# A change to a kernel

A Trainium2 kernel in raw Bass. Each change is traced through the code before it is run; then its result is given, and at the end why.

## The inputs

From the reference program:

~~~python
kernel_name = 'mk_vit_tower_d2_tok_img256_r4_4433f8'
~~~

The reference program's inputs, by name, type and shape:

~~~text
x: float32 [64, 64, 64, 3]
L0_tok_fc0_w: float32 [3, 32]
L0_tok_fc0_b: float32 [32]
L0_tok_sw0: float32 [32, 32, 20, 20]
L0_tok_cw0: float32 [32, 32]
L0_tok_cb0: float32 [32]
L0_tok_sw1: float32 [32, 32, 20, 20]
L0_tok_cw1: float32 [32, 32]
L0_tok_cb1: float32 [32]
L0_tok_sw2: float32 [32, 32, 20, 20]
L0_tok_cw2: float32 [32, 32]
L0_tok_cb2: float32 [32]
L0_tok_sw3: float32 [32, 32, 20, 20]
L0_tok_cw3: float32 [32, 32]
L0_tok_cb3: float32 [32]
L0_tok_fc1_w: float32 [32, 64]
L0_tok_fc1_b: float32 [64]
L0_tok_fc2_w: float32 [64, 1]
L0_tok_fc2_b: float32 [1]
L0_attn_Wq: float32 [64, 64]
L0_attn_Wk: float32 [64, 64]
L0_attn_Wv: float32 [64, 64]
L0_attn_Wm: float32 [64, 64]
L0_attn_W1: float32 [128, 128]
L0_attn_W2: float32 [128, 64]
L0_attn_g1: float32 [64]
L0_attn_b1: float32 [64]
L0_attn_g2: float32 [64]
L0_attn_b2: float32 [64]
L0_ffn_router_w: float32 [32, 64]
L0_ffn_router_b: float32 [32]
L0_ffn_W1: float32 [32, 64, 16]
L0_ffn_b1: float32 [32, 16]
L0_ffn_W2: float32 [32, 16, 64]
L0_ffn_b2: float32 [32, 64]
L1_attn_Wq: float32 [512, 64]
L1_attn_Wk: float32 [64, 64]
L1_attn_Wv: float32 [64, 64]
L1_attn_Wo: float32 [64, 512]
L1_ffn_W1: float32 [64, 256]
L1_ffn_b1: float32 [256]
L1_ffn_Wg: float32 [256, 8]
L1_ffn_bg: float32 [8]
L1_ffn_Wd: float32 [8, 256, 64]
L1_ffn_bd: float32 [8, 64]
~~~

## The kernel

This version passes the check below. Parts that the changes do not touch are left out, as marked.

~~~python
from contextlib import ExitStack
import numpy as np
import concourse.bass as bass
from concourse import mybir
F32 = mybir.dt.float32
ALU = mybir.AluOpType
ACT = mybir.ActivationFunctionType
AX = mybir.AxisListType
IMAGES, HEIGHT, WIDTH = 64, 64, 64
CH = 32
MODES = 20
LAYERS = 4
HID = 64
J = 4
QUARTERS = 4
QIMG = IMAGES // QUARTERS
GROUPS = QIMG // 4
PIX = HEIGHT * WIDTH
UNITS = 8
KYQ = MODES // 4
KXM = MODES // 2
TURN_KYQ = 3
TURNS = -(-KYQ // TURN_KYQ)
ROW_USES = 6
PACK = 3
PACK_K = PACK * 2 * MODES
PACKS = ((0, 0, 0, 3), (3, 0, 3, 3), (5, PACK * WIDTH, 6, 2))
WIDE = 96
BANKS = 4
def tower_stages():
    for g in range(GROUPS):
        yield 0, "coord_rows", g, 0
    for n in range(GROUPS // 2):
        yield 0, "coord_spec", n, 0
    for kyq in range(KYQ):
        for p in range(2):
            yield 0, "lift", kyq, p
    for layer in range(LAYERS):
        last = layer == LAYERS - 1
        for kyq in range(KYQ):
            yield layer, "mix", kyq, 0
            yield layer, "mix", kyq, 1
        for part in range(TURNS):
            yield layer, "turn", 0, part
        for kyq in range(KYQ):
            yield layer, "cols", 0, kyq
        yield layer, "part", 0, 0
        for g in range(GROUPS):
            for u in range(UNITS):
                if u + 1 < UNITS:
                    yield layer, "part", g, u + 1
                if g + 1 < GROUPS and 1 <= u <= TURNS:
                    yield layer, "turn", g + 1, u - 1
                yield layer, "z", g, u
                if g + 1 < GROUPS and u >= 6:
                    for kyq in ((0, 1, 2), (3, 4))[u - 6]:
                        yield layer, "cols", g + 1, kyq
                if last:
                    if u == 5:
                        yield layer, "fc2", g, 0
                    if u == 1 and g >= 1:
                        yield layer, "fc2", g - 1, 1
                    if u >= 1:
                        yield layer, "fc1", g, u - 1
                    continue
                if g >= 1 and u < 2:
                    yield layer, "pix", g - 1, UNITS - 2 + u
                if g >= 1 and u == 2:
                    for n in range(ROW_USES):
                        yield layer, "rows", g - 1, n
                if u >= 2:
                    yield layer, "pix", g, u - 2
                if g >= 1 and u == 4:
                    yield layer, "spec", g - 1, 0
                    yield layer, "spec", g - 1, 1
            if last:
                yield layer, "fc1", g, UNITS - 1
            if g + 1 < GROUPS:
                yield layer, "part", g + 1, 0
        if last:
            yield layer, "fc2", GROUPS - 1, 1
        else:
            g = GROUPS - 1
            yield layer, "pix", g, UNITS - 2
            yield layer, "pix", g, UNITS - 1
            for n in range(ROW_USES):
                yield layer, "rows", g, n
            yield layer, "spec", g, 0
            yield layer, "spec", g, 1
def in_ring(stage):
    return stage[1] not in ("z", "fc1")
RING_USES = sum(in_ring(s) for s in tower_stages())
Z_UNITS = LAYERS * GROUPS * UNITS
HEAD_UNITS = GROUPS * UNITS
assert RING_USES % BANKS == 0
def ring_counts():
    at, out = 0, {}
    for s in tower_stages():
        at += in_ring(s)
        out[s] = at
    return out
AFTER = ring_counts()
def fourier_tables():
    t64 = 2 * np.pi / 64
    w = np.arange(64)
    rows = np.zeros((2, 64, 2, 2, MODES))
    for p in range(2):
        for h1 in range(2):
            sign = (-1.0) ** (p * h1)
            a = t64 * np.outer(w, np.arange(MODES))
            rows[h1, :, p, 0, :] = sign * np.cos(a)
            rows[h1, :, p, 1, :] = -sign * np.sin(a)
    spec = np.zeros((32, 4, 2, 2, 4, KXM, 2))
    for b in range(4):
# ... lines 115 to 120 left out
    cols = np.zeros((128, TURN_KYQ, 32, 2, 2))
# ... lines 122 to 130 left out
    for ky in range(MODES):
        c = (1.0 if ky == 0 else 2.0) / 64
        for row in range(PACK):
            for to in (row, PACK + row - 1)[:1 if row == 0 else 2]:
                pix[row, 0, ky, to] = c * np.cos(t64 * ky * w)
                pix[row, 1, ky, to] = -c * np.sin(t64 * ky * w)
    f = np.float32
    wide = ((0, 0), (0, 0), (0, WIDE - 80))
    return {"rows": np.pad(rows.reshape(128, 1, 80), wide).reshape(128, WIDE).astype(f),
            "spec": np.pad(spec.reshape(128, 4, 80), wide).reshape(128, 4 * WIDE).astype(f),
            "cols": cols.reshape(128, TURN_KYQ * 128).astype(f), "pix": pix.reshape(PACK_K, (PACK + 2) * WIDTH).astype(f)}
def tower(nc, ctx, d, tok):
    def sb(name, shape):
        return ctx.enter_context(nc.sbuf_tensor(name, shape, F32))
    def sem(name):
        return ctx.enter_context(nc.semaphore(name))
    X = sb("X", [128, GROUPS, 32, 2 * WIDTH])
    W = sb("W", [128, 2, KYQ * 2 * KXM * CH])
    XT = sb("XT", [128, 32, 128])
    XP = sb("XP", [128, GROUPS, J, 128])
    T = sb("T", [128, 80 * CH])
    S = sb("S", [128, KYQ, 2, QIMG, KXM, 2])
    G = sb("G", [128, QIMG, KYQ, 2 * MODES])
    GT = sb("GT", [128, TURNS, 4, 4, CH])
    UP = sb("UP", [128, 128, MODES])
    UT = sb("UT", [PACK_K, 2, len(PACKS), 128])
    Y = sb("Y", [128, 2, 512])
    rows_c, spec_c = sb("rows_c", [128, WIDE]), sb("spec_c", [128, 2, 2, WIDE])
    cols_c, pix_c = sb("cols_c", [128, TURN_KYQ, 128]), sb("pix_c", [PACK_K, (PACK + 2) * WIDTH])
    ident = sb("ident", [128, 128])
    conv_w = sb("conv_w", [128, LAYERS, 128])
    conv_b = sb("conv_b", [128, LAYERS])
    lift_w = sb("lift_w", [MODES * J, KYQ, 128])
    lift_t = sb("lift_t", [128, 16])
    conv0_w = sb("conv0_w", [16, 128])
    fc1_w, fc1_b = sb("fc1_w", [128, 2, 128]), sb("fc1_b", [128, 1])
    fc2_w, fc2_b = sb("fc2_w", [128, 2, 32]), sb("fc2_b", [128, 1])
    H = XT[:, :, :].rearrange("p a b -> p (a b)").rearrange("p (s n) -> p s n", s=8)
    T0 = T[:, 0:GROUPS * J * 80].rearrange("p (g n j) -> p g n j", g=GROUPS, j=J)
    T3 = T[:, :].rearrange("p (n c) -> p n c", c=CH)
    G_flat = G[:, :, :, :].rearrange("p i q n -> p (i q n)")
    SC = G_flat[0:MODES * J, 0:2 * GROUPS * 80].rearrange("p (r n) -> p r n", r=2)
    S4 = S[:, :, :, :, :, :].rearrange("p q r i m c -> p q r (i m c)")
    UP_flat = UP[:, :, :].rearrange("p n k -> p (n k)")
    XT_flat = XT[:, :, :].rearrange("p a b -> p (a b)")
    z_banks = [ctx.enter_context(nc.psum_tensor(f"z_bank{i}", [128, 512], F32)) for i in range(2)]
    h_banks = [ctx.enter_context(nc.psum_tensor(f"h_bank{i}", [128, 512], F32)) for i in range(2)]
    ring = [ctx.enter_context(nc.psum_tensor(f"ring{i}", [128, 512], F32)) for i in range(BANKS)]
    consts_in, coords_in = sem("consts_in"), sem("coords_in")
    planes_in = [sem(f"planes_in{g}") for g in range(GROUPS)]
    weights_in = [sem("weights_in0"), sem("weights_in1")]
    cleared, ident_made = sem("cleared"), sem("ident_made")
    conv0_filled, conv0_made = sem("conv0_filled"), sem("conv0_made")
    ring_filled, ring_emptied = sem("ring_filled"), sem("ring_emptied")
    z_filled, z_emptied = sem("z_filled"), sem("z_emptied")
    h_filled, h_emptied = sem("h_filled"), sem("h_emptied")
    small_begun = sem("small_begun")
    mixed, coords_used, features_used = sem("mixed"), sem("coords_used"), sem("features_used")
    y_stored, y_free = sem("y_stored"), sem("y_free")
    const_loads = [(rows_c[:, :], d["rows"]), (spec_c[:, :, :, :], d["spec"].rearrange("p (a b n) -> p a b n", a=2, b=2)),
                   (cols_c[:, :, :], d["cols"].rearrange("p (k n) -> p k n", k=TURN_KYQ)),
                   (pix_c[:, :], d["pix"]),
                   (conv_w[:, :, :], d["conv_w"]), (conv_b[:, :], d["conv_b"]),
                   (lift_w[:, :, :], d["lift_w"].rearrange("p (q n) -> p q n", q=KYQ)), (lift_t[:, :], d["lift_t"]),
                   (fc1_w[:, :, :], d["fc1_w"]), (fc1_b[:, :], d["fc1_b"]),
                   (fc2_w[:, :, :], d["fc2_w"]), (fc2_b[:, :], d["fc2_b"])]
    Y_STORES = 4
    Y_USES = HEAD_UNITS // 4
    block = ctx.enter_context(nc.Block())
    @block.sync
    def _(sp):
        for dst, src in const_loads:
            sp.dma_start(dst, src).then_inc(consts_in, 16)
        with sp.Fori(0, QUARTERS) as q:
            sp.wait_ge(coords_used, q + 1)
            sp.dma_start(XP[:, :, :, :], d["x_pix"][bass.ds(q, 1), :, :].rearrange("a p (g j m) -> (a p) g j m", g=GROUPS, j=J)) \
              .then_inc(coords_in, 16)
            for layer in range(LAYERS):
                sp.wait_ge(mixed, q * LAYERS + layer + 1)
                sp.dma_start(W[:, layer % 2, :], d["spec_w"][layer, :, :]).then_inc(weights_in[layer % 2], 16)
                if layer == 1:
                    for g in range(GROUPS):
                        sp.wait_ge(features_used, q * GROUPS + g + 1)
                        src = d["x_planes"][bass.ds(q, 1), g, :, :]
                        sp.dma_start(X[0:16, g, :, :], src.rearrange("a p (r w) -> (a p) r w", r=32)) \
                          .then_inc(planes_in[g], 16)
    @block.gpsimd
    def _(pool):
        pool.memset(GT[:, :, :, :, :], 0.0).then_inc(cleared, 1)
        pool.memset(ident[:, :], 0.0).then_inc(ident_made, 1)
        pool.wait_ge(ident_made, 1)
        pool.affine_select(out=ident[:, :], in_=ident[:, :], compare_op=ALU.not_equal, fill=1.0,
                           base=0, pattern=[[-1, 128]], channel_multiplier=1).then_inc(ident_made, 1)
        for slots, count in ((ring_emptied, BANKS), (z_emptied, 2), (h_emptied, 2), (mixed, 2),
                             (coords_used, 1), (features_used, GROUPS), (y_free, 2)):
            pool.sem_inc(slots, count)
        with pool.Fori(0, QUARTERS) as q:
            for n in range(Y_USES):
                g, v = n // 2, n % 2
                pool.wait_ge(ring_emptied, q * RING_USES + BANKS + AFTER[(LAYERS - 1, "fc2", g, v)])
                for c in range(Y_STORES):
                    u = 4 * v + c
                    dst = tok[bass.ds(q * QIMG + 4 * g, 4), :].rearrange("b (h n) -> b h n", h=2)
                    pool.dma_start(dst[:, :, 256 * u:256 * u + 256],
                                   Y[32 * c:32 * c + 4, n % 2, :].rearrange("b (h n) -> b h n", h=2)).then_inc(y_stored, 16)
                pool.wait_ge(y_stored, (q * Y_USES + n + 1) * (16 * Y_STORES))
                pool.sem_inc(y_free, 1)
    @block.tensor
    def _(pe):
        pe.wait_ge(consts_in, 16 * len(const_loads))
        pe.wait_ge(ident_made, 2)
        pe.wait_ge(cleared, 1)
        pe.matmul(z_banks[0][0:16, 0:128], lift_t[:, :], conv_w[:, 0, :], start=True, stop=True).then_inc(conv0_filled, 1)
        pe.wait_ge(conv0_made, 1)
        with pe.Fori(0, QUARTERS) as q:
            z_at = h_at = 0
            for stage in tower_stages():
                layer, kind, a, b = stage
                used = AFTER[stage]
                bank = ring[(used - 1) % BANKS]
                def claim():
                    pe.wait_ge(ring_emptied, q * RING_USES + used)
                def copied(*key):
                    pe.wait_ge(ring_emptied, q * RING_USES + BANKS + AFTER[key])
                if kind == "coord_rows":
# ... lines 256 to 258 left out
                    for j in range(J):
                        mm = pe.matmul(bank[:, 80 * j:80 * j + WIDE], XP[:, a, j, :], rows_c[:, :], start=True, stop=True)
                    mm.then_inc(ring_filled, 1)
                elif kind == "coord_spec":
# ... lines 263 to 279 left out
                elif kind == "mix":
# ... lines 281 to 288 left out
                    for m in range(KXM):
                        at = ((a * 2 + b) * KXM + m) * CH
                        for j in range(4):
                            rows = slice(32 * j, 32 * j + 32)
                            mm = pe.matmul(bank[rows, 32 * m:32 * m + 32], W[rows, layer % 2, at:at + CH],
                                           S[rows, a, b, :, m, :], start=True, stop=True)
                    mm.then_inc(ring_filled, 1)
                elif kind == "turn":
                    if a == 0 and b == 0:
                        copied(layer, "mix", KYQ - 1, 1)
                    claim()
                    pe.sem_inc(small_begun, 1)
                    for k in range(4):
                        src = G[:, 4 * a + k, TURN_KYQ * b:min(KYQ, TURN_KYQ * b + TURN_KYQ), :].rearrange("p q n -> p (q n)")
                        mm = pe.transpose(bank[0:src.shape[1], 128 * k:128 * k + 128], src, ident[:, :])
                        if a == 0 and b == 0 and k == 0:
                            mm.then_inc(mixed, 1)
                    mm.then_inc(ring_filled, 1)
                elif kind == "cols":
                    copied(layer, "turn", a, b // TURN_KYQ)
                    claim()
                    for j in range(4):
                        mm = pe.matmul(bank[:, 128 * j:128 * j + 128], GT[:, b // TURN_KYQ, j, :, :], cols_c[:, b % TURN_KYQ, :], start=True, stop=True)
                    mm.then_inc(ring_filled, 1)
                elif kind == "part":
                    if b == 0:
                        copied(layer, "cols", a, KYQ - 1)
                    claim()
                    for k, (row, _, _, _) in enumerate(PACKS):
                        at = 2 * MODES * (8 * b + row)
                        mm = pe.transpose(bank[0:PACK_K, 128 * k:128 * k + 128], UP_flat[:, at:at + PACK_K], ident[:, :])
                    mm.then_inc(ring_filled, 1)
                elif kind == "z":
                    copied(layer, "part", a, b)
                    if b == 0 and layer == 0:
                        pe.wait_ge(planes_in[a], q * 16 + 16)
                    pe.wait_ge(z_emptied, q * Z_UNITS + z_at + 1)
                    zb = z_banks[z_at % 2]
                    src = X[:, a, 4 * b:4 * b + 4, :]
                    if layer == 0:
                        pe.matmul(zb[:, :], conv0_w[:, :], src[0:16], start=True, stop=False)
                    else:
                        pe.matmul(zb[:, :], conv_w[:, layer, :], src, start=True, stop=False)
                    for k, (_, col, row, n) in enumerate(PACKS):
                        mm = pe.matmul(zb[:, WIDTH * row:WIDTH * (row + n)], UT[:, b % 2, k, :], pix_c[:, col:col + WIDTH * n],
                                       start=False, stop=(k == 2))
                    mm.then_inc(z_filled, 1)
                    z_at += 1
                elif kind == "pix":
                    pe.wait_ge(z_emptied, q * Z_UNITS + 2 + (layer * GROUPS + a) * UNITS + b + 1)
                    claim()
                    for k in range(4):
                        mm = pe.transpose(bank[:, 128 * k:128 * k + 128], X[:, a, 4 * b + k, :], ident[:, :])
                    mm.then_inc(ring_filled, 1)
                elif kind == "rows":
                    if b == 0:
                        copied(layer, "pix", a, UNITS - 1)
                    claim()
                    for i in range(min(6, CH - 6 * b)):
                        lhs = XT_flat[:, 6 * b + i::CH]
                        mm = pe.matmul(bank[:, 80 * i:80 * i + WIDE], lhs, rows_c[:, :], start=True, stop=True)
                    mm.then_inc(ring_filled, 1)
                elif kind == "spec":
                    if b == 0:
                        copied(layer, "rows", a, ROW_USES - 1)
                    claim()
                    for kyq in range(KYQ):
                        for r in range(2):
                            at = (b * 2 + r) * MODES * CH + kyq * 4 * CH
                            lhs = T[:, at:at + 4 * CH]
                            mm = pe.matmul(bank[:, 80 * kyq:80 * kyq + WIDE], lhs, spec_c[:, b, r, :],
                                           start=(r == 0), stop=(r == 1))
                    mm.then_inc(ring_filled, 1)
                elif kind == "fc1":
                    pe.wait_ge(z_emptied, q * Z_UNITS + 2 + (layer * GROUPS + a) * UNITS + b + 1)
                    for pair in range(2):
                        pe.wait_ge(h_emptied, q * (2 * HEAD_UNITS) + h_at + 1)
                        mm = pe.matmul(h_banks[pair][:, :], fc1_w[:, pair, :], X[:, a, 4 * b:4 * b + 4, :],
                                       start=True, stop=True)
                        mm.then_inc(h_filled, 1)
                        h_at += 1
                elif kind == "fc2":
                    pe.wait_ge(h_emptied, q * (2 * HEAD_UNITS) + 2 + 2 * (a * UNITS + 4 * b + 4))
                    claim()
                    for pair in range(2):
                        for c in range(4):
                            mm = pe.matmul(bank[32 * c:32 * c + 32, :], fc2_w[:, pair, :], H[:, 2 * c + pair, :],
                                           start=(pair == 0), stop=(pair == 1))
                            if b == 1 and pair == 0 and c == 0:
                                mm.then_inc(features_used, 1)
                    mm.then_inc(ring_filled, 1)
    @block.scalar
    def _(act):
        act.wait_ge(consts_in, 16 * len(const_loads))
        with act.Fori(0, QUARTERS) as q:
            z_at = h_at = 0
            for layer, kind, a, b in tower_stages():
                if kind == "z":
                    act.wait_ge(z_filled, q * Z_UNITS + z_at + 1)
                    act.activation(X[:, a, 4 * b:4 * b + 4, :], z_banks[z_at % 2][:, :].rearrange("p (r w) -> p r w", r=4),
                                   ACT.Gelu, bias=conv_b[:, layer:layer + 1]).then_inc(z_emptied, 1)
                    z_at += 1
                elif kind == "fc1":
                    for pair in range(2):
                        act.wait_ge(h_filled, q * (2 * HEAD_UNITS) + h_at + 1)
                        act.activation(H[:, h_at % 8, :], h_banks[pair][:, :], ACT.Gelu,
                                       bias=fc1_b[:, 0:1]).then_inc(h_emptied, 1)
                        h_at += 1
    @block.vector
    def _(dve):
        dve.wait_ge(conv0_filled, 1)
        dve.tensor_copy(conv0_w[:, :], z_banks[0][0:16, 0:128]).then_inc(conv0_made, 1)
        dve.wait_ge(consts_in, 16 * len(const_loads))
        dve.wait_ge(cleared, 1)
        with dve.Fori(0, QUARTERS) as q:
            y_at = 0
            for stage in tower_stages():
                layer, kind, a, b = stage
                if not in_ring(stage):
                    continue
                bank = ring[(AFTER[stage] - 1) % BANKS]
                dve.wait_ge(ring_filled, q * RING_USES + AFTER[stage])
                if kind == "coord_rows":
                    copy = dve.tensor_copy(T0[:, a, :, :].rearrange("p n j -> p j n"), bank[:, 0:320].rearrange("p (j n) -> p j n", j=J))
                elif kind == "coord_spec":
                    dst = SC[:, :, 160 * a:160 * a + 160].rearrange("p r (g n) -> p g r n", g=2)
                    copy = dve.tensor_copy(dst, bank[0:MODES * J, 0:320].rearrange("p (g r n) -> p g r n", g=2, r=2))
                elif kind == "lift":
                    copy = dve.tensor_copy(S4[:, a, b, :], bank[:, 0:320])
                elif kind == "mix":
                    dst = G[:, :, a, 20 * b:20 * b + 20].rearrange("p i (m c) -> p i m c", c=2)
                    copy = dve.tensor_copy(dst, bank[:, 0:320].rearrange("p (m i c) -> p i m c", m=KXM, c=2))
                elif kind == "turn":
                    rows = 2 * MODES * min(TURN_KYQ, KYQ - TURN_KYQ * b)
                    copy = dve.tensor_copy(GT[0:rows, b, :, :, :].rearrange("p j k o -> p k j o"),
                                           bank[0:rows, :].rearrange("p (k j o) -> p k j o", k=4, j=4))
                elif kind == "cols":
                    copy = dve.tensor_copy(UP[:, :, 4 * b:4 * b + 4].rearrange("p n j -> p j n"),
                                           bank[:, :].rearrange("p (j n) -> p j n", j=4))
                elif kind == "part":
                    copy = dve.tensor_copy(UT[:, b % 2, :, :], bank[0:PACK_K, 0:384].rearrange("p (k n) -> p k n", k=3))
                elif kind == "pix":
                    copy = dve.tensor_copy(XT[:, 4 * b:4 * b + 4, :], bank[:, :].rearrange("p (r n) -> p r n", r=4))
                elif kind == "rows":
                    n = min(6, CH - 6 * b)
                    copy = dve.tensor_copy(T3[:, :, 6 * b:6 * b + n].rearrange("p n c -> p c n"),
                                           bank[:, 0:80 * n].rearrange("p (c n) -> p c n", n=80))
                elif kind == "spec":
                    dst = S4.rearrange("p q r (g n) -> p g r q n", g=GROUPS)[:, a, b, :, :]
                    copy = dve.tensor_copy(dst, bank[:, 0:400].rearrange("p (q n) -> p q n", q=KYQ))
                else:
                    dve.wait_ge(y_free, q * Y_USES + y_at + 1)
                    copy = dve.tensor_scalar(Y[:, y_at % 2, :].rearrange("p (h r w) -> p r h w", h=2, w=WIDTH),
                                             bank[:, :].rearrange("p (r h w) -> p r h w", r=4, h=2),
                                             fc2_b[:, 0:1], None, ALU.add)
                    y_at += 1
                copy.then_inc(ring_emptied, 1)
TILES = IMAGES * HEIGHT // 128 // QUARTERS
STREAMS = 2
TS = TILES // STREAMS
NT = TS * 128
C = WIDTH
EXPERTS, EHID = 32, 16
HEADS = 8
FHID, FEXPERTS = 256, 8
LN_EPS = 1e-5
ATT_EPS = 1e-6
NORMS = 6
D_BANKS, A_BANKS = 2, 2
ACT_TAKES = ("xT", "msgT", "catT", "up", "routeT", "hiddenT", "attnT", "q4", "v4", "ffnT", "ffn1")
NO_BANK = ("norm", "scale", "pick", "soft", "gates", "result")
NORM_BEFORE = {"xT": 1, "catT": 2, "routeT": 4, "attnT": 5, "ffnT": 6}
def first_half():
    for kind, a in (("norm", 0), ("scale", 0), ("xT", 0), ("qT", 0), ("kv", 0), ("outer", 0), ("outer", 1), ("msg", 0), ("msg", 1),
                    ("msgT", 0), ("merge", 0), ("scale", 1), ("catT", 0), ("up", 0), ("down", 0), ("scale", 2),
                    ("norm", 3), ("scale", 3), ("routeT", 0), ("route", 0), ("pick", 0)):
        yield kind, a
    for t in range(TS + 1):
        if t < TS:
            yield "hidden", t
        if t >= 1:
            yield "hiddenT", t - 1
    yield "pickT", 0
    yield "expert", 0
def second_half():
    for kind, n in (("norm", 1), ("scale", 1), ("attnT", 1), ("k4", 1), ("q4", 4), ("v4", 1)):
# ... lines 475 to 483 left out
    for kind, n in (("attend", 1), ("norm", 1), ("scale", 1), ("ffnT", 1), ("ffn1", 2), ("gate", 1), ("gates", 1), ("gateT", 1),
                    ("ffn2", TS), ("ffnb", 1), ("result", 1)):
        for a in range(n):
            yield kind, 5 if kind in ("norm", "scale") else a
HALVES = (tuple(first_half()), tuple(second_half()))
LENGTH = {"norm": 3, "scale": 2, "merge": 3, "down": 3, "pick": 4, "gates": 7, "msg": 3, "soft": 2, "score": 2}
class Chunk:
    def __init__(self, register):
        self.register = register
    def count(self, per_chunk, n):
        return self.register * per_chunk + n
LAG = 0.05
def in_turns(chunk):
    both = []
    lengths = [LENGTH.get(kind, 1) for kind, _ in HALVES[0] + HALVES[1]]
    for s in range(STREAMS):
        for n, (kind, a) in enumerate(HALVES[0] + HALVES[1]):
            both.append((sum(lengths[:n]) / sum(lengths) + s * LAG, s, n, (s, chunk, kind, a)))
    return [stage for _, _, _, stage in sorted(both, key=lambda x: x[:3])]
def schedule(engine, run):
    with engine.Fori(0, QUARTERS) as i:
        run(in_turns(Chunk(i)), i)
def bank_uses(mine):
    return {st: n + 1 for n, st in enumerate(st for st in HALVES[0] + HALVES[1] if st[0] not in NO_BANK and mine(st[0]))}
NORM_OF = {"merge": 1, "down": 2}
D_AFTER = bank_uses(lambda kind: kind not in ACT_TAKES)
A_AFTER = bank_uses(lambda kind: kind in ACT_TAKES)
D_USES, A_USES = len(D_AFTER), len(A_AFTER)
assert D_USES % D_BANKS == 0 and A_USES % A_BANKS == 0
def tokens(nc, ctx, d, tok, out):
    def sb(name, shape):
        return ctx.enter_context(nc.sbuf_tensor(name, shape, F32))
    def sem(name):
        return ctx.enter_context(nc.semaphore(name))
    def sems(name):
        return [sem(f"{name}{s}") for s in range(STREAMS)]
# ... lines 520 to 537 left out
    Q = sb("Q", [128, S2, NT])
    k_exp, K = (sb(n, [128, S2, TS, C]) for n in ("k_exp", "K"))
    V = sb("V", [128, S2, TS, 2, 128])
    KV = sb("KV", [128, S2, TS, 2, 128])
# ... lines 542 to 563 left out
    d_banks = [[ctx.enter_context(nc.psum_tensor(f"d_bank{s}{i}", [128, 512], F32)) for i in range(D_BANKS)] for s in range(S2)]
    a_banks = [[ctx.enter_context(nc.psum_tensor(f"a_bank{s}{i}", [128, 512], F32)) for i in range(A_BANKS)] for s in range(S2)]
    weights_in, rows_read, stored = sem("weights_in"), sems("rows_read"), sems("stored")
    rows_used, result_free = sems("rows_used"), sems("result_free")
    t_ready, cleared = sem("t_ready"), sem("t_cleared")
# ... lines 569 to 576 left out
    READY = 9
    block = ctx.enter_context(nc.Block())
    @block.sync
    def _(sp):
        tok_v = tok.rearrange("(q s t p) c -> q p s t c", q=QUARTERS, s=S2, p=128)
        for s in range(S2):
            sp.dma_start(rows_in[:, s, :, :], tok_v[0, :, s, :, :]).then_inc(rows_read[s], 16)
        for dst, src in loads:
            full = tuple(slice(None) for _ in dst.shape)
            sp.dma_start(dst[full], src).then_inc(weights_in, 16)
        with sp.Fori(0, QUARTERS - 1) as c:
            for s in range(S2):
                sp.wait_ge(rows_used[s], c + 1)
                sp.dma_start(rows_in[:, s, :, :], tok_v[bass.ds(c + 1, 1), :, s, :, :].rearrange("a p t c -> (a p) t c")) \
                  .then_inc(rows_read[s], 16)
            for s in range(S2):
                sp.wait_ge(stored[s], 16 * c + 16)
                sp.sem_inc(result_free[s], 1)
        for s in range(S2):
            sp.wait_ge(stored[s], 16 * QUARTERS)
    @block.gpsimd
    def _(pool):
        zeros = (ident[:, :], cat[:, :, :, :], ext[:, :, :, :], V[:, :, :, :, :])
        for zero in zeros:
            pool.memset(zero, 0.0).then_inc(t_ready, 1)
        pool.memset(eps[:, :], LN_EPS).then_inc(t_ready, 1)
        pool.wait_ge(t_ready, 5)
        pool.affine_select(out=ident[:, :], in_=ident[:, :], compare_op=ALU.not_equal, fill=1.0,
                           base=0, pattern=[[-1, 128]], channel_multiplier=1).then_inc(t_ready, 1)
        pool.wait_ge(t_ready, 6)
        pool.memset(ext[:, :, :, C:C + 1], 1.0).then_inc(t_ready, 1)
        for i in range(2):
            pool.wait_ge(t_ready, 7 + i)
            pool.memset(V[64 * i:64 * i + 64, :, :, i, 64:128], 1.0).then_inc(t_ready, 1)
        for s in range(S2):
            pool.sem_inc(d_emptied[s], D_BANKS)
            pool.sem_inc(a_emptied[s], A_BANKS)
            pool.sem_inc(result_free[s], 1)
        out_v = out.rearrange("(q s t p) c -> q p s t c", q=QUARTERS, s=S2, p=128)
        with pool.Fori(0, QUARTERS) as c:
            for s in range(S2):
                pool.wait_ge(result_ready[s], c + 1)
                pool.sem_inc(store_begun, 1)
                pool.dma_start(out_v[bass.ds(c, 1), :, s, :, :].rearrange("a p t c -> (a p) t c"), result[:, s, :, :]).then_inc(stored[s], 16)
    @block.tensor
    def _(pe):
        pe.wait_ge(weights_in, 16 * len(loads))
        pe.wait_ge(t_ready, READY)
        pe.wait_ge(cleared, 4)
        def run(stages, lap):
            for s, c, kind, a in stages:
# ... lines 628 to 633 left out
                def copied(kind_before, a_before=0):
                    nonlocal d_count, a_count
                    key = (kind_before, a_before)
                    if kind_before in ACT_TAKES:
                        a_count = max(a_count, A_BANKS + A_AFTER[key])
                    else:
                        d_count = max(d_count, D_BANKS + D_AFTER[key])
                def by_tile(step, terms):
                    for t in range(TS):
                        pairs = terms(t)
                        for k, (lhs, rhs) in enumerate(pairs):
                            mm = pe.matmul(bank[:, step * t:step * t + WIDE], lhs, rhs, start=(k == 0), stop=(k == len(pairs) - 1))
                    return mm
# ... lines 647 to 760 left out
                elif kind == "ffnb":
                    mm = by_tile(C, lambda t: [(gwT[:, s, :], w["fbd"][:, t, :])])
                mm.then_inc(a_filled[s] if for_act else d_filled[s], 1)
        schedule(pe, run)
    @block.scalar
    def _(act):
        act.wait_ge(t_ready, READY)
        steps = [0]
        def run(stages, lap):
            for s, c, kind, a in stages:
                def filled():
                    act.wait_ge(d_filled[s], c.count(D_USES, D_AFTER[(kind, a)]))
                    return d_banks[s][(D_AFTER[(kind, a)] - 1) % D_BANKS]
                def exp_below_zero(dst, src, done):
                    act.activation(dst, src, ACT.Relu, scale=-1.0).then_inc(act_step, 1)
                    steps[0] += 1
                    act.wait_ge(act_step, lap * (2 * STREAMS) + steps[0])
                    act.activation(dst, dst, ACT.Exp, scale=-1.0).then_inc(done, 1)
                if kind in ("norm", "merge", "down"):
                    act.wait_ge(has_var[s], c.count(NORMS, NORM_OF.get(kind, a) + 1))
                    act.activation(std[:, s, :], var[:, s, :], ACT.Sqrt, bias=eps[:, 0:1], scale=1.0 / C).then_inc(has_std[s], 1)
                elif kind == "qT":
                    exp_below_zero(q_exp[:, s, :], filled()[0:64, :], q_exped[s])
                elif kind == "kv":
                    b = filled()[:, :].rearrange("p (t k) -> p t k", t=TS)
                    exp_below_zero(k_exp[:, s, :, :], b[:, :, 0:64], k_exped[s])
                elif kind == "score":
                    act.wait_ge(d_emptied[s], c.count(D_USES, D_BANKS + D_AFTER[(kind, a)]))
                    slot = attn[:, s, a % 3, :, :]
                    act.activation(slot, slot, ACT.Exp, scale=8.0 ** -0.5).then_inc(exped[s], 1)
                elif kind == "gates":
                    act.wait_ge(gate_logits[s], c.count(1, 1))
                    act.activation(ge[:, s, :, :], ge[:, s, :, :], ACT.Exp).then_inc(gate_exped[s], 1)
                elif kind in ACT_TAKES:
                    used = A_AFTER[(kind, a)]
                    act.wait_ge(a_filled[s], c.count(A_USES, used))
                    b = a_banks[s][(used - 1) % A_BANKS]
                    fn = ACT.Copy
                    if kind in ("xT", "msgT", "catT", "routeT", "attnT", "ffnT"):
                        dst = xT[:, s, :]
                    elif kind == "up":
                        dst, fn = upT[:, s, :], ACT.Relu
                    elif kind == "hiddenT":
                        dst = hiddenT[:, s, a, :, :].rearrange("p k n -> p (k n)")
                    elif kind == "q4":
                        dst = q4[:, s, a, :]
                    elif kind == "v4":
                        dst = V4[:, s, :, :].rearrange("p i k -> p (i k)")
                    else:
                        dst, fn = fT[:, s, a, :], ACT.Gelu
                    act.activation(dst, b[:, :], fn).then_inc(a_emptied[s], 1)
        schedule(act, run)
    @block.vector
    def _(dve):
        for zero in (Q[:, :, :], KV[:, :, :, :, :], K4[:, :, :, :, :], gwT[:, :, :]):
            dve.memset(zero, 0.0).then_inc(cleared, 1)
        dve.wait_ge(cleared, 4)
        dve.wait_ge(weights_in, 16 * len(loads))
        dve.wait_ge(t_ready, READY)
        DVE_STEPS = 60
        steps = [0]
        def run(stages, lap):
            def link(ins):
                ins.then_inc(dve_step, 1)
                steps[0] += 1
                dve.wait_ge(dve_step, lap * (DVE_STEPS * STREAMS) + steps[0])
            def taken():
                dve.wait_ge(d_emptied[s], c.count(D_USES, D_BANKS + D_AFTER[(kind, a)]))
            def wide_of(ap, n):
                return ap.unsqueeze(2).to_broadcast([128, ap.shape[1], n])
            def centre(src):
                link(dve.tensor_reduce(mean[:, s, :], src, AX.X, ALU.add))
                return dve.scalar_tensor_tensor(out=centered[:, s, :, :], in0=wide_of(mean[:, s, :], C), scalar=-1.0 / C, in1=src,
                                                op0=ALU.mult, op1=ALU.add)
            def spread():
                x = centered[:, s, :, :]
                link(dve.tensor_tensor(squared[:, s, :, :], x, x, ALU.mult))
                dve.tensor_reduce(var[:, s, :], squared[:, s, :, :], AX.X, ALU.add).then_inc(has_var[s], 1)
            for s, c, kind, a in stages:
# ... lines 840 to 849 left out
                elif kind == "scale":
# ... lines 851 to 859 left out
                    link(dve.tensor_tensor(x, x, gain[0][:, :].unsqueeze(1).to_broadcast(rows), ALU.mult))
                    dve.tensor_tensor(gain[2], x, gain[1][:, :].unsqueeze(1).to_broadcast(rows), ALU.add).then_inc(normed[s], 1)
                    if a == 2:
                        dve.wait_ge(normed[s], c.count(NORMS, 3))
# ... lines 864 to 924 left out
                elif kind == "score":
                    b = bank[:, :].rearrange("p (h t) -> p h t", h=HEADS)
                    link(dve.tensor_reduce(peak[:, s, a % 2, :], b, AX.X, ALU.max))
                    dve.tensor_tensor(attn[:, s, a % 3, :, :], b, wide_of(peak[:, s, a % 2, :], 64), ALU.subtract).then_inc(d_emptied[s], 1)
                elif kind == "soft":
                    dve.wait_ge(exped[s], c.count(TS, a + 1))
# ... lines 931 to 939 left out
                elif kind == "gate":
                    rows = [128, TS, FEXPERTS]
                    dve.tensor_tensor(gl[:, s, :, :], bank[:, 0:TS * FEXPERTS].rearrange("p (t e) -> p t e", t=TS),
                                      w["bg"][:, :].unsqueeze(1).to_broadcast(rows), ALU.add).then_inc(d_emptied[s], 1)
                    taken()
                    link(dve.tensor_reduce(gtop[:, s, :], gl[:, s, :, :], AX.X, ALU.max))
                    dve.tensor_tensor(ge[:, s, :, :], gl[:, s, :, :], wide_of(gtop[:, s, :], FEXPERTS), ALU.subtract).then_inc(gate_logits[s], 1)
                elif kind == "gates":
                    rows = [128, TS, FEXPERTS]
# ... lines 949 to 976 left out
def program(nc, d, out):
    with ExitStack() as ctx:
        tok = nc.dram_tensor("tok", (IMAGES, PIX), F32, kind="Internal").ap()
        tower(nc, ctx, d, tok)
    with ExitStack() as ctx:
        tokens(nc, ctx, d, tok.rearrange("b (s c) -> (b s) c", c=C), out.rearrange("b s c -> (b s) c"))
_OUTS = [((64, 64, 64), 'float32')]
def block_diagonal(a, n):
    out = np.zeros((n, a.shape[0], n, a.shape[1]), a.dtype)
    for i in range(n):
        out[i, :, i, :] = a
    return out.reshape(n * a.shape[0], n * a.shape[1])
def lay_out(x):
# ... lines 990 to 995 left out
    fc1 = np.zeros((128, 2, 128), f)
    fc2 = np.zeros((128, 2, 32), f)
    for pair in range(2):
        fc1[64 * pair:64 * pair + 64, pair] = block_diagonal(x["L0_tok_fc1_w"], 2)
        fc2[:, pair, 2 * pair:2 * pair + 2] = block_diagonal(x["L0_tok_fc2_w"], 2)
    out = {
# ... lines 1002 to 1005 left out
        "conv_b": np.stack([np.tile(x[f"L0_tok_cb{i}"], 4) for i in range(LAYERS)], axis=1),
        "lift_w": block_diagonal(block_diagonal(fc0, 4), KYQ), "lift_t": block_diagonal(fc0.T, 4),
        "fc1_w": fc1, "fc1_b": np.tile(x["L0_tok_fc1_b"], 2)[:, None],
        "fc2_w": fc2, "fc2_b": np.full((128, 1), x["L0_tok_fc2_b"][0]),
    }
    out.update(fourier_tables())
    def below(a, columns=0, rows=128, at=0):
        b = np.zeros((rows,) + a.shape[1:-1] + (max(columns, a.shape[-1]),), f)
        b[at:at + a.shape[0], ..., :a.shape[-1]] = a
        return b
    def with_bias(w, b):
        return np.concatenate([w, b[None]], axis=0)
    heads = np.arange(64) // 8
    rep = lambda v: np.tile(v[None], (128, 1))
# ... lines 1020 to 1030 left out
    out.update({
        "wq1": below(x["L0_attn_Wq"]), "wkv": below(np.concatenate([x["L0_attn_Wk"], x["L0_attn_Wv"]], axis=1)),
        "headmask": np.tile((heads[:, None] == heads[None, :]).astype(f), (1, 2)),
# ... lines 1034 to 1046 left out
def kernel(**inputs):
    import concourse.bacc as _bacc
    from concourse.bass_utils import run_bass_kernel_spmd as _run
    nc = _bacc.Bacc("TRN2", target_bir_lowering=False, num_devices=1)
    laid = lay_out({k: np.asarray(v) for k, v in inputs.items()})
    d = {k: nc.dram_tensor(f"in_{k}", v.shape, mybir.dt.from_np(v.dtype), kind="ExternalInput").ap() for k, v in laid.items()}
    out = nc.dram_tensor("out_0", (64, 64, 64), F32, kind="ExternalOutput").ap()
    program(nc, d, out)
    r = _run(nc, [{f"in_{k}": v for k, v in laid.items()}], core_ids=[0])
    return r.results[0]["out_0"]
~~~

## The check

Each version is built for the chip and then run in the instruction-level simulator with its race detector on. The run must end, and the outputs must be finite and agree with the reference within bounds. A version can fail by a data race, a semaphore race, a deadlock, NaN or inf, wrong values, a read of memory that it has not written, or a refusal by the build. The simulator fills memory that was never written with NaN and refuses most reads of bytes that still belong to an earlier tile. The race detector takes semaphore waits and drains, with what follows from them, as order. Queue order serves between TensorE's matmuls and transposes, except in the row-tile case below; on another engine it does not order a compute instruction's write after an earlier compute instruction's read, whatever the distance. It also counts as data races, when nothing orders them, two engines on one PSUM bank and 32-partition quadrant, reads included; two matmuls from different row tiles of one tiling mode into one bank and quadrant; and two Pool instructions in which different Q7 cores both read or both write the same 16 partitions, the cores being counted from each operand's start partition. A wait on an engine's compute instruction covers its earlier compute instructions. Most reads of SBUF or PSUM bytes last written under another tensor's name are refused, padding included.

## Change 1, to the kernel above

~~~diff
--- before.py
+++ after.py
@@ -3,6 +3,7 @@
 import concourse.bass as bass
 from concourse import mybir
 F32 = mybir.dt.float32
+F32R = mybir.dt.float32r
 ALU = mybir.AluOpType
 ACT = mybir.ActivationFunctionType
 AX = mybir.AxisListType
@@ -42,19 +43,25 @@
             yield layer, "mix", kyq, 1
         for part in range(TURNS):
             yield layer, "turn", 0, part
-        for kyq in range(KYQ):
-            yield layer, "cols", 0, kyq
+        for n in range(4 * TURNS):
+            yield layer, "cols", 0, n
         yield layer, "part", 0, 0
+        if layer > 0:
+            yield layer, "split", 0, 0
         for g in range(GROUPS):
             for u in range(UNITS):
                 if u + 1 < UNITS:
                     yield layer, "part", g, u + 1
+                    if layer > 0:
+                        yield layer, "split", g, u + 1
+                if last and u >= 1:
+                    yield layer, "head_split", g, u - 1
                 if g + 1 < GROUPS and 1 <= u <= TURNS:
                     yield layer, "turn", g + 1, u - 1
                 yield layer, "z", g, u
                 if g + 1 < GROUPS and u >= 6:
-                    for kyq in ((0, 1, 2), (3, 4))[u - 6]:
-                        yield layer, "cols", g + 1, kyq
+                    for n in range(4):
+                        yield layer, "cols", g + 1, 4 * (u - 6) + n
                 if last:
                     if u == 5:
                         yield layer, "fc2", g, 0
@@ -74,9 +81,12 @@
                     yield layer, "spec", g - 1, 0
                     yield layer, "spec", g - 1, 1
             if last:
+                yield layer, "head_split", g, UNITS - 1
                 yield layer, "fc1", g, UNITS - 1
             if g + 1 < GROUPS:
                 yield layer, "part", g + 1, 0
+                if layer > 0:
+                    yield layer, "split", g + 1, 0
         if last:
             yield layer, "fc2", GROUPS - 1, 1
         else:
@@ -88,11 +98,14 @@
             yield layer, "spec", g, 0
             yield layer, "spec", g, 1
 def in_ring(stage):
-    return stage[1] not in ("z", "fc1")
+    return stage[1] not in ("z", "fc1", "split", "head_split")
 RING_USES = sum(in_ring(s) for s in tower_stages())
 Z_UNITS = LAYERS * GROUPS * UNITS
 HEAD_UNITS = GROUPS * UNITS
 assert RING_USES % BANKS == 0
+SPLITS = sum(s[1] in ("turn", "split", "head_split") for s in tower_stages())
+Z_SPLITS = (LAYERS - 1) * GROUPS * UNITS
+PRODUCTS = ((0, 0), (0, 1), (1, 0))
 def ring_counts():
     at, out = 0, {}
     for s in tower_stages():
@@ -151,24 +164,29 @@
     T = sb("T", [128, 80 * CH])
     S = sb("S", [128, KYQ, 2, QIMG, KXM, 2])
     G = sb("G", [128, QIMG, KYQ, 2 * MODES])
-    GT = sb("GT", [128, TURNS, 4, 4, CH])
+    GT = ctx.enter_context(nc.sbuf_tensor("GT", [128, 2, TURNS, 4, 4, CH], F32R))
     UP = sb("UP", [128, 128, MODES])
     UT = sb("UT", [PACK_K, 2, len(PACKS), 128])
     Y = sb("Y", [128, 2, 512])
+    XS = ctx.enter_context(nc.sbuf_tensor("XS", [128, 2, 2, 512], F32R))
+    HS = ctx.enter_context(nc.sbuf_tensor("HS", [128, 2, 2, 512], F32R))
+    conv_r = ctx.enter_context(nc.sbuf_tensor("conv_r", [128, 2, LAYERS, 128], F32R))
+    fc1_r = ctx.enter_context(nc.sbuf_tensor("fc1_r", [128, 2, 2, 128], F32R))
     rows_c, spec_c = sb("rows_c", [128, WIDE]), sb("spec_c", [128, 2, 2, WIDE])
-    cols_c, pix_c = sb("cols_c", [128, TURN_KYQ, 128]), sb("pix_c", [PACK_K, (PACK + 2) * WIDTH])
+    cols_c = ctx.enter_context(nc.sbuf_tensor("cols_c", [128, 2, TURN_KYQ * 128], F32R))
+    pix_c = sb("pix_c", [PACK_K, (PACK + 2) * WIDTH])
     ident = sb("ident", [128, 128])
-    conv_w = sb("conv_w", [128, LAYERS, 128])
     conv_b = sb("conv_b", [128, LAYERS])
     lift_w = sb("lift_w", [MODES * J, KYQ, 128])
     lift_t = sb("lift_t", [128, 16])
     conv0_w = sb("conv0_w", [16, 128])
-    fc1_w, fc1_b = sb("fc1_w", [128, 2, 128]), sb("fc1_b", [128, 1])
+    fc1_b = sb("fc1_b", [128, 1])
     fc2_w, fc2_b = sb("fc2_w", [128, 2, 32]), sb("fc2_b", [128, 1])
     H = XT[:, :, :].rearrange("p a b -> p (a b)").rearrange("p (s n) -> p s n", s=8)
     T0 = T[:, 0:GROUPS * J * 80].rearrange("p (g n j) -> p g n j", g=GROUPS, j=J)
     T3 = T[:, :].rearrange("p (n c) -> p n c", c=CH)
     G_flat = G[:, :, :, :].rearrange("p i q n -> p (i q n)")
+    wholes = [cols_w, fc1_w, conv_w] = [G_flat[:, 0:384], G_flat[:, 384:640], G_flat[:, 640:1152]]
     SC = G_flat[0:MODES * J, 0:2 * GROUPS * 80].rearrange("p (r n) -> p r n", r=2)
     S4 = S[:, :, :, :, :, :].rearrange("p q r i m c -> p q r (i m c)")
     UP_flat = UP[:, :, :].rearrange("p n k -> p (n k)")
@@ -184,15 +202,16 @@
     ring_filled, ring_emptied = sem("ring_filled"), sem("ring_emptied")
     z_filled, z_emptied = sem("z_filled"), sem("z_emptied")
     h_filled, h_emptied = sem("h_filled"), sem("h_emptied")
-    small_begun = sem("small_begun")
+    small_begun, high_made = sem("small_begun"), sem("high_made")
+    weights_split, x_split, head_split = sem("weights_split"), sem("x_split"), sem("head_split")
     mixed, coords_used, features_used = sem("mixed"), sem("coords_used"), sem("features_used")
     y_stored, y_free = sem("y_stored"), sem("y_free")
     const_loads = [(rows_c[:, :], d["rows"]), (spec_c[:, :, :, :], d["spec"].rearrange("p (a b n) -> p a b n", a=2, b=2)),
-                   (cols_c[:, :, :], d["cols"].rearrange("p (k n) -> p k n", k=TURN_KYQ)),
+                   (cols_w, d["cols"]),
                    (pix_c[:, :], d["pix"]),
-                   (conv_w[:, :, :], d["conv_w"]), (conv_b[:, :], d["conv_b"]),
+                   (conv_w, d["conv_w"].rearrange("p l n -> p (l n)")), (conv_b[:, :], d["conv_b"]),
                    (lift_w[:, :, :], d["lift_w"].rearrange("p (q n) -> p q n", q=KYQ)), (lift_t[:, :], d["lift_t"]),
-                   (fc1_w[:, :, :], d["fc1_w"]), (fc1_b[:, :], d["fc1_b"]),
+                   (fc1_w, d["fc1_w"].rearrange("p a n -> p (a n)")), (fc1_b[:, :], d["fc1_b"]),
                    (fc2_w[:, :, :], d["fc2_w"]), (fc2_b[:, :], d["fc2_b"])]
     Y_STORES = 4
     Y_USES = HEAD_UNITS // 4
@@ -216,7 +235,7 @@
                           .then_inc(planes_in[g], 16)
     @block.gpsimd
     def _(pool):
-        pool.memset(GT[:, :, :, :, :], 0.0).then_inc(cleared, 1)
+        pool.memset(GT[:, :, :, :, :, :], 0.0).then_inc(cleared, 1)
         pool.memset(ident[:, :], 0.0).then_inc(ident_made, 1)
         pool.wait_ge(ident_made, 1)
         pool.affine_select(out=ident[:, :], in_=ident[:, :], compare_op=ALU.not_equal, fill=1.0,
@@ -240,8 +259,9 @@
         pe.wait_ge(consts_in, 16 * len(const_loads))
         pe.wait_ge(ident_made, 2)
         pe.wait_ge(cleared, 1)
-        pe.matmul(z_banks[0][0:16, 0:128], lift_t[:, :], conv_w[:, 0, :], start=True, stop=True).then_inc(conv0_filled, 1)
+        pe.matmul(z_banks[0][0:16, 0:128], lift_t[:, :], conv_w[:, 0:128], start=True, stop=True).then_inc(conv0_filled, 1)
         pe.wait_ge(conv0_made, 1)
+        pe.wait_ge(weights_split, 6)
         with pe.Fori(0, QUARTERS) as q:
             z_at = h_at = 0
             for stage in tower_stages():
@@ -305,14 +325,16 @@
                             mm.then_inc(mixed, 1)
                     mm.then_inc(ring_filled, 1)
                 elif kind == "cols":
-                    copied(layer, "turn", a, b // TURN_KYQ)
+                    turn, j = b // 4, b % 4
+                    copied(layer, "turn", a, turn)
                     claim()
-                    for j in range(4):
-                        mm = pe.matmul(bank[:, 128 * j:128 * j + 128], GT[:, b // TURN_KYQ, j, :, :], cols_c[:, b % TURN_KYQ, :], start=True, stop=True)
+                    n = 128 * min(TURN_KYQ, KYQ - TURN_KYQ * turn)
+                    for k, (data, table) in enumerate(PRODUCTS):
+                        mm = pe.matmul(bank[:, 0:n], GT[:, data, turn, j, :, :], cols_c[:, table, 0:n], start=(k == 0), stop=(k == 2))
                     mm.then_inc(ring_filled, 1)
                 elif kind == "part":
                     if b == 0:
-                        copied(layer, "cols", a, KYQ - 1)
+                        copied(layer, "cols", a, 4 * TURNS - 1)
                     claim()
                     for k, (row, _, _, _) in enumerate(PACKS):
                         at = 2 * MODES * (8 * b + row)
@@ -328,7 +350,9 @@
                     if layer == 0:
                         pe.matmul(zb[:, :], conv0_w[:, :], src[0:16], start=True, stop=False)
                     else:
-                        pe.matmul(zb[:, :], conv_w[:, layer, :], src, start=True, stop=False)
+                        pe.wait_ge(x_split, q * Z_SPLITS + ((layer - 1) * GROUPS + a) * UNITS + b + 1)
+                        for k, (data, weight) in enumerate(PRODUCTS):
+                            pe.matmul(zb[:, :], conv_r[:, weight, layer, :], XS[:, b % 2, data, :], start=(k == 0), stop=False)
                     for k, (_, col, row, n) in enumerate(PACKS):
                         mm = pe.matmul(zb[:, WIDTH * row:WIDTH * (row + n)], UT[:, b % 2, k, :], pix_c[:, col:col + WIDTH * n],
                                        start=False, stop=(k == 2))
@@ -360,11 +384,12 @@
                                            start=(r == 0), stop=(r == 1))
                     mm.then_inc(ring_filled, 1)
                 elif kind == "fc1":
-                    pe.wait_ge(z_emptied, q * Z_UNITS + 2 + (layer * GROUPS + a) * UNITS + b + 1)
+                    pe.wait_ge(head_split, q * HEAD_UNITS + a * UNITS + b + 1)
                     for pair in range(2):
                         pe.wait_ge(h_emptied, q * (2 * HEAD_UNITS) + h_at + 1)
-                        mm = pe.matmul(h_banks[pair][:, :], fc1_w[:, pair, :], X[:, a, 4 * b:4 * b + 4, :],
-                                       start=True, stop=True)
+                        for k, (data, weight) in enumerate(PRODUCTS):
+                            mm = pe.matmul(h_banks[pair][:, :], fc1_r[:, weight, pair, :], HS[:, b % 2, data, :],
+                                           start=(k == 0), stop=(k == 2))
                         mm.then_inc(h_filled, 1)
                         h_at += 1
                 elif kind == "fc2":
@@ -399,11 +424,30 @@
         dve.wait_ge(conv0_filled, 1)
         dve.tensor_copy(conv0_w[:, :], z_banks[0][0:16, 0:128]).then_inc(conv0_made, 1)
         dve.wait_ge(consts_in, 16 * len(const_loads))
+        parts = [t.rearrange("p s a n -> p s (a n)") if len(t.shape) == 4 else t for t in (cols_c[:, :, :], fc1_r[:, :, :, :], conv_r[:, :, :, :])]
+        for whole, part in zip(wholes, parts):
+            dve.tensor_copy(part[:, 0, :], whole).then_inc(weights_split, 1)
+        dve.wait_ge(weights_split, 3)
+        for whole, part in zip(wholes, parts):
+            dve.tensor_tensor(part[:, 1, :], whole, part[:, 0, :], ALU.subtract).then_inc(weights_split, 1)
+        dve.wait_ge(weights_split, 6)
         dve.wait_ge(cleared, 1)
         with dve.Fori(0, QUARTERS) as q:
-            y_at = 0
+            y_at = splits = 0
             for stage in tower_stages():
                 layer, kind, a, b = stage
+                def split(src, high, low):
+                    nonlocal splits
+                    dve.tensor_copy(high, src).then_inc(high_made, 1)
+                    splits += 1
+                    dve.wait_ge(high_made, q * SPLITS + splits)
+                    return dve.tensor_tensor(low, src, high, ALU.subtract)
+                if kind in ("split", "head_split"):
+                    of = layer - 1 if kind == "split" else layer
+                    dve.wait_ge(z_emptied, q * Z_UNITS + 2 + (of * GROUPS + a) * UNITS + b + 1)
+                    to, done = (XS, x_split) if kind == "split" else (HS, head_split)
+                    unit = X[:, a, 4 * b:4 * b + 4, :].rearrange("p r w -> p (r w)")
+                    split(unit, to[:, b % 2, 0, :], to[:, b % 2, 1, :]).then_inc(done, 1)
                 if not in_ring(stage):
                     continue
                 bank = ring[(AFTER[stage] - 1) % BANKS]
@@ -420,11 +464,13 @@
                     copy = dve.tensor_copy(dst, bank[:, 0:320].rearrange("p (m i c) -> p i m c", m=KXM, c=2))
                 elif kind == "turn":
                     rows = 2 * MODES * min(TURN_KYQ, KYQ - TURN_KYQ * b)
-                    copy = dve.tensor_copy(GT[0:rows, b, :, :, :].rearrange("p j k o -> p k j o"),
-                                           bank[0:rows, :].rearrange("p (k j o) -> p k j o", k=4, j=4))
+                    src = bank[0:rows, :].rearrange("p (k j o) -> p k j o", k=4, j=4)
+                    high, low = (GT[0:rows, part, b, :, :, :].rearrange("p j k o -> p k j o") for part in range(2))
+                    copy = split(src, high, low)
                 elif kind == "cols":
-                    copy = dve.tensor_copy(UP[:, :, 4 * b:4 * b + 4].rearrange("p n j -> p j n"),
-                                           bank[:, :].rearrange("p (j n) -> p j n", j=4))
+                    n = min(TURN_KYQ, KYQ - TURN_KYQ * (b // 4))
+                    dst = UP[:, :, 4 * TURN_KYQ * (b // 4) + b % 4::4][:, :, 0:n]
+                    copy = dve.tensor_copy(dst.rearrange("p n k -> p k n"), bank[:, 0:128 * n].rearrange("p (k n) -> p k n", k=n))
                 elif kind == "part":
                     copy = dve.tensor_copy(UT[:, b % 2, :, :], bank[0:PACK_K, 0:384].rearrange("p (k n) -> p k n", k=3))
                 elif kind == "pix":
~~~

### Trace

1. Hunks in order.
   - F32R alias added.
   - tower_stages: cols goes from 5 to 8 stages per group; split (layers 1 to 3) and head_split (last layer) are new stages.
   - in_ring excludes both. SPLITS, Z_SPLITS and PRODUCTS are new.
   - Buffers: GT doubles and becomes F32R; XS, HS, conv_r, fc1_r are new; cols_c doubles; conv_w, fc1_w, cols_w become views of G.
   - Semaphores high_made, weights_split, x_split, head_split are new. Three const loads are retargeted.
   - Pool memset covers the larger GT.
   - PE: conv0 reads the view, and PE waits weights_split 6 after it; cols, z (in layers 1 to 3) and fc1 become three products; the z_emptied wait of fc1 becomes a head_split wait.
   - DVE: weight splitting in the prologue, a split helper, and new turn and cols copies.

2. Ring count. Per layer: mix 10, turn 8, cols 32, part 32 = 82, four times 328. Layers 0 to 2 add pix 32, rows 24, spec 8, in all 192. fc2 adds 8 and the opening 4+2+10 = 16. The total is 544, and 544 % 4 = 0, so the assert holds and bank rotation stays aligned across quarters.

3. Space, bytes per partition.
   - X 65536, W 25600, XT 16384, XP 8192, T 10240, S 12800, G 12800 make 151552.
   - GT 8192, UP 10240, UT 3072, Y 4096 make 177152.
   - XS 8192, HS 8192, conv_r 4096, fc1_r 2048 make 199680.
   - rows_c 384, spec_c 1536, cols_c 3072, pix_c 1280, ident 512, conv_b 16, lift_w 2560, lift_t 64, conv0_w 512, fc1_b 4, fc2_w 256, fc2_b 4 make 209880.
   - The Trainium skill's SBUF page gives about 208 KiB usable. Some 2900 bytes remain, more than 32-byte padding of three tiny tensors takes. The aliasing into G appears to be what makes it fit.

4. Do the weight views in G survive until used? They are G columns 0:384, 384:640, 640:1152, with sizes 384, 256, 512 matching the parts. The DMAs write under the name G, and PE and DVE read after consts_in. The first overwrite is coord_spec into SC (columns 0:640), later mix. DVE reaches it after `dve.wait_ge(weights_split, 6)`, which covers its own reads, and the conv0 read by PE is covered by `dve.wait_ge(conv0_filled, 1)`. Nothing overwrites them early.

5. Is the prologue split ordered? Three copies raise weights_split to 3, the DVE waits 3, then the subtractions read part 0; PE waits 6. All increments come from one engine. This read-after-write has its semaphore.

6. Do cols indices agree? Stage n has turn = n//4, j = n%4. Turn 0: n = 384 columns, bank[:, 128k+m] goes to `UP[:, :, j::4][:, :, 0:3]`, modes j, 4+j, 8+j, that is 4·kyq+j for kyq 0 to 2. Turn 1: 256 columns, start 12+j, giving 12+j and 16+j, exactly two. The old layout is 4b+j with the same table index b%3. For turn 1 the rows 80 to 127 of GT are zero in both halves from the memset. The last key `4 * TURNS - 1` = 7 exists. The mapping is identical.

7. Can GT or UP be overwritten while PE reads them? The turn of g+1 runs at u = 1, 2; its ring_filled wait covers the earlier cols matmuls of g, since matmuls complete in program order. UP of g+1 is written from u = 6 on; the last UP read of g is part(g,7), issued at u = 6 ahead of cols. The ring_filled wait of cols covers it.

8. The turn split: `dve.tensor_copy(high, src)` raises high_made, the DVE waits q·SPLITS+splits, then subtracts PSUM src minus SBUF high. Only one input is in PSUM, three free dims each, both reads precede the ring_emptied increment on the subtraction. SPLITS counts exactly the stages that call the helper, so quarter offsets match.

9. XS slot reuse. split(g,u+1) writes slot (u+1)%2, last read by z(g,u-1). The only explicit wait in it ahead of its first write to XS is on z_emptied of the previous layer; does that suffice? No, but just before it DVE waits ring_filled for part(g,u+1), which PE issues after z(g,u-1). For split(g+1,0), slot 0 was read by z(g,6), and part(g+1,0) comes after z(g,7). The earlier DVE read of high is also covered, because that z had waited x_split.

10. HS slot reuse near the tail. head_split(g,b) writes the slot read by fc1(g,b-2). At g = 3, u = 7 there is no part, and no cols in the whole g = 3 pass, so the last ring wait is part(3,7), issued before fc1(3,5). head_split(3,7) overwrites slot 1, read by fc1(3,5). Its own wait is z_emptied for z(3,7); ACT raised that after z_filled from z(3,7), and PE issues that z at u = 7, after fc1(3,5) at u = 6. The chain orders it. In general z(g,b) follows fc1(g,b-2). At b = 0 and 1 of a new group, the slots' old readers fc1(g-1,6) and fc1(g-1,7) precede part(g,0).

11. Removed fc1 wait. fc1 no longer reads X; HS follows the z_emptied wait on DVE. X reuse: in layers 1 to 3 ACT rewrites a unit after z_filled, and that z waited x_split, after both DVE reads. The sync load into X[0:16] waits features_used, raised by fc2(g,1), which follows all of fc1(g), hence head_split(g). First quarter: the preload count of 4 admits it when X is still unread.

12. Values of x_split: layer 1, a=0, b=0 waits q·96+1; middle, layer 2, a=1, b=3 waits q·96+44; last, layer 3, a=3, b=7 waits q·96+96. DVE emits splits in that same order. head_split runs q·32+1 to q·32+32 likewise.

13. Deadlock? DVE at head_split(g,u-1) waits for ACT's z(g,u-1), which needs part and x_split for u-1, both earlier in the shared order. ACT before it needs fc1(g,u-3), whose head_split is earlier too. Every wait points backwards in one stage order, so no cycle closes.

14. PE products: conv_r and XS are both F32R, K = 128, moving 512 columns; cols moves 384 or 256. Start is on k = 0 alone, each group owns its bank, and the fp32 pack matmuls of z then add. The omitted low×low term is second order. The Trainium skill does not say how float32r rounds on a Vector write, nor about a Pool memset of it; all F32R operands are nonetheless produced by writes to F32R tensors. The omitted lines concern coord, lift and mix loops, table and layout code plus tokens; the verdict does not lean on them.

15. Weighing. No printed line shows a race, an unwritten read or an unmet wait. The riskiest access is the write of HS by head_split(3,7), closed by its z_emptied wait through z(3,7). Residual doubt is float32r legality or precision and the 3 KiB of space. A pass is the forecast.

Verdict before the run: it passes the check (chance of passing: 82 in 100).

### Result

The version was refused by the build.

~~~text
AssertionError: memset: ap has dtype dt.float32r, which MEMSET cannot write (the compiler back end fails NEFF generation with NCC_IXCG864, an ISA check); memset a float32 bitcast of the access pattern instead, ap.bitcast(dt.float32), which fills it with the constant's float32 bits (a float32r matmul truncates the low 12 mantissa bits of whatever the tile holds)
  line 1100, in kernel: program(nc, d, out)
  line 1026, in program: tower(nc, ctx, d, tok)
  line 236, in tower: @block.gpsimd
  line 238, in _: pool.memset(GT[:, :, :, :, :, :], 0.0).then_inc(cleared, 1)
~~~

## Trying a fix

The build stops at `pool.memset(GT[:, :, :, :, :, :], 0.0)`: MEMSET cannot write an access pattern of dtype float32r. The changed line `GT = ctx.enter_context(nc.sbuf_tensor("GT", [128, 2, TURNS, 4, 4, CH], F32R))` set it off; GT was F32 before. Step 14 only left this memset open. The zeros are still needed: the turn copy fills rows 0 to 119 for turn 0 and 0 to 79 for turn 1, while the cols matmuls read all 128 rows of both halves. A repair can write the same zero bytes under a dtype that MEMSET takes, while GT stays F32R for the products. So the memset gets a float32 bitcast; +0.0 has no mantissa bits to truncate. XS, HS, conv_r, fc1_r and cols_c are written in full by DVE copies and subtractions, and no other printed memset targets an F32R tensor.

~~~diff
--- before.py
+++ after.py
@@ -236,5 +236,5 @@
     @block.gpsimd
     def _(pool):
-        pool.memset(GT[:, :, :, :, :, :], 0.0).then_inc(cleared, 1)
+        pool.memset(GT[:, :, :, :, :, :].bitcast(F32), 0.0).then_inc(cleared, 1)
         pool.memset(ident[:, :], 0.0).then_inc(ident_made, 1)
         pool.wait_ge(ident_made, 1)
~~~

The bitcast names the same 4-byte elements of the same tensor, so coverage, the `cleared` count and the SBUF total stay as they were; the allocations had already passed when the memset failed. The remaining risk was hidden behind this refusal: float32r outputs of `tensor_copy` and `tensor_tensor`, the accumulation of float32r and fp32 matmuls in one z group, and whether the high and low parts keep enough precision. The waits traced hold, so a pass is likely. Chance of passing: 84 in 100.

The patched version passed the check.

The pass confirms that the float32 bitcast is accepted and that no second fault lay behind the refusal in this check; the patched version was not run on a chip. The patch cures the fault for the check and gives up nothing: GT stays `F32R`, and no wait or buffer is added. Dropping the memset and letting the `cols` matmuls contract over the written rows alone would be another place to mend; no run tried it.

## Why change 1 failed

The rule that decides the case is the builder's, stated in its message: MEMSET cannot take a float32r access pattern, and the refusal falls while the Pool block is being emitted, before any instruction runs. In the kernel before the change the same fill was legal, because `GT = sb("GT", [128, TURNS, 4, 4, CH])` allocated a float32 tensor.

On a chip. The build refuses this version, so no program exists and nothing reaches a chip.

The trace in hindsight. Step 14 went wrong. It left a Pool memset of float32r open, then closed with "all F32R operands are nonetheless produced by writes to F32R tensors". That assumed every writing instruction may produce float32r. Step 15 then left float32r legality as residual doubt under a forecast of a pass. Step 1 had listed the memset only as covering "the larger GT", without its new dtype. The printed declaration of GT with `F32R` beside the Pool memset showed the one fill of a retyped tensor. That MEMSET refuses it is a builder rule stated by the message.

The numbers of steps 2, 3 and 12 recount correctly: 544 ring uses, 209880 bytes, and the x_split targets 1, 44 and 96. The patched version, with the same allocations, splits and slot reuse, passed the check.

To carry over. When a change makes a tensor float32r, by retyping it or as a new one, list every instruction that writes it and check that each may write that dtype. The build refuses a memset of a float32r access pattern; filling a float32 bitcast of it, as here, is accepted.
